# Embedding, local attention, then full attention beside a top-2 expert layer

A Trainium2 kernel in raw Bass, and a series of changes to it. Each change is traced through the code, then its result is given.

The kernel handles `B` = 4 sequences, the first three in a `Fori` loop on each engine and the last in an unrolled `row(B - 1, False)`, with the next sequence's local layer begun inside the current row. Queries and keys are split into three bf16 parts by the scalar, vector and gpsimd engines, and `sync` stores them to `scratch` and loads them back as the stacked rows of `QS` and `KS`. The tensor engine makes row scores in the two `SC` banks, from which the vector engine takes row maxima; it then makes scores in `ST` for the exponentials and products with `VS` in `OB`. The experts run in eight pairs of two matmul results in the `ST` banks, which `add_expert` weights by `comb` and adds to `y`, while the full layer's first row scores run beside them. Counting semaphores, with targets mostly formed by `at`, order the work between the engines.

## The inputs

The reference program's inputs, by name, type and shape:

~~~text
x: int32 [4, 512]
L0_tok_W: float32 [50257, 256]
L0_attn_Wq: float32 [256, 256]
L0_attn_bq: float32 [256]
L0_attn_Wk: float32 [256, 256]
L0_attn_bk: float32 [256]
L0_attn_Wv: float32 [256, 256]
L0_attn_bv: float32 [256]
L0_attn_Wo: float32 [256, 256]
L0_attn_bo: float32 [256]
L0_ffn_W_qkv: float32 [256, 768]
L0_ffn_b_qkv: float32 [768]
L0_ffn_W_gate: float32 [256, 8]
L0_ffn_b_gate: float32 [8]
L0_ffn_W_experts: float32 [8, 256, 256]
L0_ffn_b_experts: float32 [8, 256]
~~~

## The kernel

This version passes the check below. Parts that the changes do not touch are left out, as marked.

~~~python
from contextlib import ExitStack
import numpy as np
import concourse.bass as bass
from concourse import mybir
F32 = mybir.dt.float32
BF16 = mybir.dt.bfloat16
I32 = mybir.dt.int32
U32 = mybir.dt.uint32
ALU = mybir.AluOpType
ACT = mybir.ActivationFunctionType
AX = mybir.AxisListType
P = 128
B = 4
T = 512
NT = T // P
D = 256
NC = D // P
H = 16
HD = D // H
G = 4
GH = H // G
E = 8
TOP_K = 2
PARTS = 3
Q_PART = [0, 0, 1, 1, 0, 2]
K_PART = [0, 1, 0, 1, 2, 0]
NB = len(Q_PART)
SHIFT_ROW = NB * HD
KROWS = SHIFT_ROW + 2
VW = 32
UNITS = G * NT
LEAD = (7, 6)
EPS = 1e-5
NEG = -1.0e38
SCALE = float(HD) ** -0.5
TWO_ONES = float(np.array([0x3F803F80], np.uint32).view(np.float32)[0])
LOCAL, FULL = 0, 1
SMAX_TILES = (2, 4)
EXPS = (1, 2)
PAIRS = NT * E // 4
BESIDE = [0, 0, 0, 0, 4, 6, 6, 6, 2]
BIAS_PAIR = 2
FIRST_SHIFT = 2
def at(b, per_batch, k):
    return b * per_batch + k
def expert_bank(s):
    return 2 * (s // E) + s % 2, s % E // 2, (s + 2) % 4
def ahead_of(kind, b, u, more):
    head = u + LEAD[kind]
    if head < H:
        return [(kind, b, SMAX_TILES[kind] * head + i) for i in range(SMAX_TILES[kind])]
    if kind == FULL and more:
        first, end = (-(-SMAX_TILES[LOCAL] * LEAD[LOCAL] * (head - H + j) // LEAD[FULL]) for j in (0, 1))
        return [(LOCAL, b + 1, k) for k in range(first, end)]
    return []
def tower(nc, x, tok_w, wq, bq, wk, bk, wv, bv, wo, bo, wqkv, bqkv, wg, bg, wexp, bexp, out):
    with ExitStack() as ctx:
        def sb(name, shape, dt=F32):
            return ctx.enter_context(nc.sbuf_tensor(name, shape, dt))
        def sem(name):
            return ctx.enter_context(nc.semaphore(name))
        def both(name):
            return [sem(f"local_{name}"), sem(f"full_{name}")]
        ids = sb("ids", [P, B * NT], I32)
        h = sb("h", [P, B * NT, D])
# ... lines 66 to 83 left out
        QS = [sb(f"QS{k}", [P, H, T], BF16) for k in (0, 1)]
        KS = [sb(f"KS{k}", [P, H, T], BF16) for k in (0, 1)]
        VS = [sb(f"VS{k}", [P, NT, H, VW]) for k in (0, 1)]
        prob = sb("prob", [P, 2, GH, T])
        OT = sb("OT", [P, T])
        AO = xn[FULL]
        AOT = xT[FULL]
        AF = sb("AF", [P, NT, GH * HD])
# ... lines 92 to 118 left out
        SC = [ctx.enter_context(nc.psum_tensor(f"SC{i}", [P, T], F32)) for i in (0, 1)]
        ST = ctx.enter_context(nc.psum_tensor("ST", [P, 4, T], F32))
        OB = ctx.enter_context(nc.psum_tensor("OB", [P, T], F32))
        X = ctx.enter_context(nc.psum_tensor("X", [P, T], F32))
        X_bf = X[:, :].bitcast(BF16)
        ST_local = ST[:, :, :].rearrange("p a (i w) -> p (a i) w", i=2)
        xT_bank = [[SC[0][:, :], SC[1][:, :]], [ST[:, 0, :], ST[:, 1, :]]]
        qk_bank = [[SC[0][:, :], SC[1][:, :], ST[:, 2, :], ST[:, 3, :]], [ST[:, i, :] for i in (2, 3, 0, 1)]]
        scratch = [nc.dram_tensor(f"scratch{k}", [4, P, PARTS, T], BF16).ap() for k in (0, 1)]
        s_ids = sem("ids_loaded")
        s_first = sem("first_rows_gathered")
        s_gather = sem("other_rows_gathered")
        s_w = sem("qkv_weights_loaded")
        s_w2 = sem("other_weights_loaded")
        s_const = sem("constants_set")
        s_zero = sem("zeros_set")
        s_ones = sem("ones_set")
        s_stats = both("stats")
        s_join = both("halves_joined")
# ... lines 138 to 165 left out
        s_norm = both("group_normalised")
        s_hb = sem("bo_added")
        s_ao_ps = sem("AO_turned")
        s_ao = sem("AOT")
        s_wo_ps = sem("projected")
        s_h2 = sem("h2")
        s_gate_ps = sem("gate_in_psum")
        s_gs = sem("gate_steps")
        s_gexp = sem("gate_exp")
        s_comb = sem("comb")
        s_comb_ps = sem("comb_turned")
        s_combT = sem("combT")
        s_eb_ps = sem("expert_bias_in_psum")
        s_y0 = sem("y_begun")
        s_moe_ps = sem("expert_in_psum")
        s_moe = sem("expert_added")
        s_yadd = sem("attention_added")
        s_out = sem("output_written")
        GATE_STEPS = 9
        QK_LOADS, OTHER_LOADS = 9, 12
        block = ctx.enter_context(nc.Block())
        @block.sync
        def _(sp):
            sp.dma_start(ids[:, :], x).then_inc(s_ids, 16)
            for dst, src in ((w_q, wq), (w_k, wk), (w_v, wv)):
                sp.dma_start(dst[:, :, :], src.rearrange("(c p) n -> p c n", p=P)).then_inc(s_w, 16)
            for j, src in enumerate((bq, bk)):
                for c in range(NC):
                    sp.dma_start(qk_bias[LOCAL][:, j, c:c + 1], src[c * P:(c + 1) * P].unsqueeze(1)).then_inc(s_w, 16)
            for dst, src in ((v_bias[LOCAL], bv), (o_bias, bo)):
                sp.dma_start(dst[:, :], src.rearrange("(a n) -> a n", a=1).to_broadcast([P, D])).then_inc(s_w, 16)
            sp.dma_start(w_o[:, :, :], wo.rearrange("(c p) n -> p c n", p=P)).then_inc(s_w2, 16)
            sp.dma_start(w_qkv[:, :, :], wqkv.rearrange("(c p) n -> p c n", p=P)).then_inc(s_w2, 16)
            sp.dma_start(w_gate[:, :, :], wg.rearrange("(c p) n -> p c n", p=P)).then_inc(s_w2, 16)
            for c in range(NC):
                sp.dma_start(w_exp[:, c, :, :], wexp[:, c * P:(c + 1) * P, :].rearrange("e p n -> p e n"))\
                    .then_inc(s_w2, 16)
            for j in range(2):
                for c in range(NC):
                    sp.dma_start(qk_bias[FULL][:, j, c:c + 1], bqkv[j * D + c * P:j * D + (c + 1) * P].unsqueeze(1))\
                        .then_inc(s_w2, 16)
            sp.dma_start(v_bias[FULL][:, :], bqkv[2 * D:3 * D].rearrange("(a n) -> a n", a=1).to_broadcast([P, D]))\
                .then_inc(s_w2, 16)
            sp.dma_start(gate_bias[:, :], bg.rearrange("(a n) -> a n", a=1).to_broadcast([P, E])).then_inc(s_w2, 16)
            sp.dma_start(exp_bias[:, :], bexp).then_inc(s_w2, 16)
            def stack(kind, b):
                for m in range(NC):
                    for i in (2 * m, 2 * m + 1):
                        sp.wait_ge(s_part3[kind], at(b, 4, i + 1))
                        sp.dma_start(scratch[kind][i], parts[kind][:, i, :, :]).then_inc(s_written[kind], 16)
                    sp.wait_ge(s_written[kind], at(b, 64, 32 * (m + 1)))
                    for j in range(NB):
                        for tile, part, dst in ((2 * m, Q_PART[j], QS), (2 * m + 1, K_PART[j], KS)):
                            src = scratch[kind][tile, :, part, :].rearrange("(n r) t -> r n t", r=HD)
                            sp.dma_start(dst[kind][j * HD:(j + 1) * HD, m * 8:(m + 1) * 8, :], src)\
                                .then_inc(s_stacked[m][kind], 16)
            def shift_rows(kind, b, g):
                sp.wait_ge(s_shT[kind], at(b, G, g + 1))
                for j in range(2):
                    sp.dma_start(QS[kind][SHIFT_ROW + j:SHIFT_ROW + j + 1, g * GH:(g + 1) * GH, :],
                                 shiftT[kind][j * GH:(j + 1) * GH, :]).then_inc(s_shrow[kind], 16)
            out_v = out.rearrange("b (w p) d -> b p w d", p=P)
            def row(b, more):
                for g in range(1, G):
                    shift_rows(LOCAL, b, g)
                if more:
                    stack(LOCAL, b + 1)
                stack(FULL, b)
                for g in range(G):
                    shift_rows(FULL, b, g)
                if more:
                    shift_rows(LOCAL, b + 1, 0)
                sp.wait_ge(s_yadd, at(b, G, G))
                sp.dma_start(out_v[b], y[:, :, :]).then_inc(s_out, 16)
            stack(LOCAL, 0)
            shift_rows(LOCAL, 0, 0)
            with sp.Fori(0, B - 1) as b:
                row(b, True)
            row(B - 1, False)
            for kind in (LOCAL, FULL):
                sp.wait_ge(s_written[kind], at(B, 64, 0))
            sp.wait_ge(s_out, at(B, 16, 1))
        @block.gpsimd
        def _(pool):
            pool.memset(minus_half[:, :], -0.5).then_inc(s_zero, 1)
            pool.memset(eps[:, :], EPS).then_inc(s_zero, 1)
            pool.memset(ident[:, :], 0.0).then_inc(s_zero, 1)
            pool.memset(ident_bf[:, :], 0.0).then_inc(s_zero, 1)
            pool.memset(mask_q[:, :], 0.0).then_inc(s_zero, 1)
            pool.memset(mask_k[:, :], 0.0).then_inc(s_zero, 1)
            pool.memset(before[:, :, :], 1.0).then_inc(s_zero, 1)
            def gather(t):
                pool.indirect_dma_start(
                    h[:, t, :], None, tok_w,
                    bass.IndirectOffsetOnAxis(ap=ids[:, t:t + 1].bitcast(U32), axis=0),
                ).then_inc(s_first if t < NT else s_gather, 16)
            pool.wait_ge(s_ids, 16)
            for t in range(NT):
                gather(t)
            pool.wait_ge(s_zero, 7)
            for m in (ident, ident_bf):
                pool.affine_select(out=m[:, :], in_=m[:, :], compare_op=ALU.not_equal, fill=1.0, base=0,
# ... lines 268 to 274 left out
            def inv_std(kind, b):
                pool.wait_ge(s_mv[kind], at(b, 2, 2))
                pool.tensor_tensor(var_eps[:, :], var[kind][:, :], eps[:, :], ALU.add)\
                    .then_inc(s_eps[kind], 1)
                pool.wait_ge(s_eps[kind], at(b, 1, 1))
                pool.tensor_tensor(rstd[kind][:, :], var_eps[:, :], minus_half[:, :], ALU.pow)\
                    .then_inc(s_rstd[kind], 1)
            def third_part(kind, b, i):
                pool.wait_ge(s_part2[kind], at(b, 4, i + 1))
                pool.tensor_tensor(parts[kind][:, i, 2, :], rest[kind][:, i % 2, :], parts[kind][:, i, 1, :],
                                   ALU.subtract).then_inc(s_part3[kind], 1)
            def add_bo(b):
                pool.wait_ge(s_xn[LOCAL], at(b, NT, NT))
                for t in range(NT):
                    pool.tensor_tensor(h[:, b * NT + t, :], h[:, b * NT + t, :], o_bias[:, :], ALU.add)\
                        .then_inc(s_hb, 1)
            def row(b, more):
                if more:
                    inv_std(LOCAL, b + 1)
                    for i in (0, 1):
                        third_part(LOCAL, b + 1, i)
                inv_std(FULL, b)
                if more:
                    for i in (2, 3):
                        third_part(LOCAL, b + 1, i)
                for i in range(4):
                    third_part(FULL, b, i)
                if more:
                    add_bo(b + 1)
                for g in range(G):
                    pool.wait_ge(s_norm[FULL], at(b, G, g + 1))
                    pool.wait_ge(s_moe, at(b, NT * E, NT * E))
                    part = y[:, :, g * GH * HD:(g + 1) * GH * HD]
                    pool.tensor_tensor(part, part, AF[:, :, :], ALU.add).then_inc(s_yadd, 1)
            inv_std(LOCAL, 0)
            for i in range(4):
                third_part(LOCAL, 0, i)
            for t in range(NT, B * NT):
                gather(t)
            pool.wait_ge(s_w, 16 * QK_LOADS)
            add_bo(0)
            with pool.Fori(0, B - 1) as b:
                row(b, True)
            row(B - 1, False)
        @block.scalar
        def _(act):
            def first_part(kind, b, i):
                act.wait_ge(s_qk_ps[kind], at(b, 4, i + 1))
                act.activation(parts[kind][:, i, 0, :], qk_bank[kind][i], ACT.Identity,
                               bias=qk_bias[kind][:, i % 2, i // 2:i // 2 + 1]).then_inc(s_part1[kind], 1)
            def second_part(kind, b, i):
                act.wait_ge(s_rest[kind], at(b, 4, i + 1))
                act.copy(parts[kind][:, i, 1, :], rest[kind][:, i % 2, :]).then_inc(s_part2[kind], 1)
            def copy_AO(b, c):
                act.wait_ge(s_ao_ps, at(b, NC, c + 1))
                act.copy(AOT[:, c, :], ST[:, c, :]).then_inc(s_ao, 1)
# ... lines 331 to 342 left out
            def exps(kind, b, u):
# ... lines 344 to 348 left out
                for e in range(EXPS[kind]):
# ... lines 350 to 353 left out
                    else:
                        w = 2 * P if u % NT < NT - 1 else P
                        dst, src = prob[:, slot, :, 0:w], ST_local[:, 4 * slot:4 * slot + 4, 0:w]
                    act.activation(dst, src, ACT.Exp, scale=SCALE).then_inc(s_prob[kind], 1)
            def slots(kind, b, more):
                for u in range(UNITS):
                    exps(kind, b, u)
                    if u % 4 == 1 + kind and u < 12:
                        copy_shift(kind, b, u // 4 + 1)
                    if u == 14 and kind == FULL and more:
                        copy_shift(LOCAL, b + 1, 0)
                    if u % 4 == 0 and u > 0:
                        copy_OT(kind, b, u // 4 - 1)
                copy_OT(kind, b, G - 1)
            def row(b, more):
                slots(LOCAL, b, more)
                copy_AO(b, 0)
                if more:
                    first_part(LOCAL, b + 1, 0)
                    first_part(LOCAL, b + 1, 1)
                copy_AO(b, 1)
                if more:
                    second_part(LOCAL, b + 1, 0)
                    second_part(LOCAL, b + 1, 1)
                    first_part(LOCAL, b + 1, 2)
                    first_part(LOCAL, b + 1, 3)
                for c in range(NC):
                    act.wait_ge(s_xT_ps[FULL], at(b, NC, c + 1))
                    act.copy(xT[FULL][:, c, :], xT_bank[FULL][c]).then_inc(s_xT[FULL], 1)
                if more:
                    second_part(LOCAL, b + 1, 2)
                    second_part(LOCAL, b + 1, 3)
                act.wait_ge(s_gs, at(b, GATE_STEPS, 3))
                act.activation(gexp[:, :, :], logit[:, :, :], ACT.Exp).then_inc(s_gexp, 1)
                for m in range(NC):
                    first_part(FULL, b, 2 * m)
                    first_part(FULL, b, 2 * m + 1)
                    second_part(FULL, b, 2 * m)
                    second_part(FULL, b, 2 * m + 1)
                act.wait_ge(s_comb_ps, at(b, 1, 1))
                act.copy(combT[:, :], X[0:E, :]).then_inc(s_combT, 1)
                copy_shift(FULL, b, 0)
                slots(FULL, b, more)
            act.wait_ge(s_w, 16 * QK_LOADS)
            for m in range(NC):
                first_part(LOCAL, 0, 2 * m)
# ... lines 400 to 408 left out
        def _(dve):
            def row_stats(kind, b, t):
                src = h[:, b * NT + t, :] if kind == LOCAL else h2[:, t, :]
                dve.bn_stats(stats[:, t, :], src).then_inc(s_stats[kind], 1)
            def mean_var(kind, b):
                dve.wait_ge(s_stats[kind], at(b, NT, NT))
                mean_e, sq_e, mean_o, sq_o = (stats[:, :, j] for j in (1, 2, 4, 5))
                dve.tensor_tensor(apart[:, :], mean_e, mean_o, ALU.subtract).then_inc(s_join[kind], 1)
                dve.tensor_tensor(mean[kind][:, :], mean_e, mean_o, ALU.add).then_inc(s_join[kind], 1)
                dve.tensor_tensor(var[kind][:, :], sq_e, sq_o, ALU.add).then_inc(s_join[kind], 1)
                dve.wait_ge(s_join[kind], at(b, 4, 3))
                dve.scalar_tensor_tensor(out=apart[:, :], in0=apart[:, :], scalar=0.25, in1=apart[:, :],
                                         op0=ALU.mult, op1=ALU.mult).then_inc(s_join[kind], 1)
                dve.tensor_scalar(mean[kind][:, :], mean[kind][:, :], 0.5, None, ALU.mult).then_inc(s_mv[kind], 1)
                dve.wait_ge(s_join[kind], at(b, 4, 4))
                dve.scalar_tensor_tensor(out=var[kind][:, :], in0=var[kind][:, :], scalar=1.0 / D, in1=apart[:, :],
                                         op0=ALU.mult, op1=ALU.add).then_inc(s_mv[kind], 1)
# ... lines 426 to 431 left out
            def copy_x(b):
                for c in range(NC):
                    dve.wait_ge(s_xT_ps[LOCAL], at(b, NC, c + 1))
                    dve.tensor_copy(xT[LOCAL][:, c, :], xT_bank[LOCAL][c]).then_inc(s_xT[LOCAL], 1)
            def leave_rest(kind, b, i):
                dve.wait_ge(s_part1[kind], at(b, 4, i + 1))
                if i >= 2:
                    dve.wait_ge(s_part3[kind], at(b, 4, i - 1))
                dve.scalar_tensor_tensor(out=rest[kind][:, i % 2, :], in0=qk_bank[kind][i],
                                         scalar=qk_bias[kind][:, i % 2, i // 2:i // 2 + 1],
                                         in1=parts[kind][:, i, 0, :], op0=ALU.add, op1=ALU.subtract)\
                    .then_inc(s_rest[kind], 1)
            def store_v(kind, b, j):
                dve.wait_ge(s_v_ps[kind], at(b, 2, j + 1))
                dve.tensor_tensor(VS[kind][:, 2 * j:2 * j + 2, :, 0:HD],
                                  SC[j][:, :].rearrange("p (t n d) -> p t n d", t=2, n=H),
                                  v_bias[kind][:, :].rearrange("p (o n d) -> p o n d", o=1, n=H)
                                  .to_broadcast([P, 2, H, HD]), ALU.add).then_inc(s_v[kind], 1)
            def maxima(kind, b, k):
                n = SMAX_TILES[kind]
                head, i = k // n, k % n
                dve.wait_ge(s_sc_ps[kind], at(b, n * H, k + 1))
                if kind == FULL:
                    dve.tensor_reduce(neg_max[FULL][:, i, head:head + 1], SC[k % 2][:, :], AX.X, ALU.max,
                                      negate=True).then_inc(s_max[kind], 1)
                else:
                    dve.tensor_reduce(neg_max[LOCAL][:, 2 * i:2 * i + 2, head],
                                      SC[k % 2][:, :].rearrange("p (w k) -> p w k", w=2), AX.X, ALU.max,
                                      negate=True).then_inc(s_max[kind], 1)
                if (k + 1) % (n * GH) == 0:
                    g = head // GH
                    own = neg_max[kind][:, :, g * GH:(g + 1) * GH]
                    dve.wait_ge(s_max[kind], at(b, n * H, k + 1))
                    if g > 0:
                        dve.wait_ge(s_shT_ps[kind], at(b, G, g))
                    dve.tensor_copy(shift[kind][:, :, 0:GH], own).then_inc(s_sh1[kind], 1)
                    dve.wait_ge(s_sh1[kind], at(b, G, g + 1))
                    dve.tensor_tensor(shift[kind][:, :, GH:2 * GH], own, shift[kind][:, :, 0:GH], ALU.subtract)\
                        .then_inc(s_sh[kind], 1)
            def normalise(kind, b, g):
                dve.wait_ge(s_OT_ps[kind], at(b, G, g + 1))
                o = X[:, :].rearrange("p (t i v) -> p t i v", t=NT, i=GH)
                dve.reciprocal(rden[:, :, :], o[:, :, :, HD]).then_inc(s_rden[kind], 1)
                dve.wait_ge(s_rden[kind], at(b, G, g + 1))
                if kind == FULL and g > 0:
                    dve.wait_ge(s_yadd, at(b, G, g))
                dst = AF[:, :, :] if kind == FULL else AO[:, :, g * GH * HD:(g + 1) * GH * HD]
                for t in range(NT):
                    last = dve.tensor_tensor(dst[:, t, :].rearrange("p (i d) -> p i d", i=GH), o[:, t, :, 0:HD],
                                             rden[:, t, :].unsqueeze(2).to_broadcast([P, GH, HD]), ALU.mult)
                last.then_inc(s_norm[kind], 1)
            def slots(kind, b, more):
                for u in range(UNITS):
                    if u % 4 == 2 - 2 * kind and u >= 6:
                        normalise(kind, b, u // 4 - 1 - kind)
                    for step in ahead_of(kind, b, u, more):
                        maxima(*step)
                    if kind == LOCAL and more and u == 9:
                        for t in range(NT):
                            row_stats(LOCAL, b + 1, t)
                        mean_var(LOCAL, b + 1)
                    if kind == LOCAL and more and u == 11:
                        norm_apply(LOCAL, b + 1)
                    if kind == LOCAL and more and u == 13:
                        copy_x(b + 1)
                for g in range(G - 1 - kind, G):
                    normalise(kind, b, g)
            def gate_step(b, ins, k):
                ins.then_inc(s_gs, 1)
                dve.wait_ge(s_gs, at(b, GATE_STEPS, k))
            def gate_logits(b):
                def step(ins, k):
                    gate_step(b, ins, k)
                dve.wait_ge(s_gate_ps, at(b, 1, 1))
                step(dve.tensor_tensor(logit[:, :, :], X[:, 0:NT * E].rearrange("p (t e) -> p t e", t=NT),
                                       gate_bias[:, :].unsqueeze(1).to_broadcast([P, NT, E]), ALU.add), 1)
                step(dve.tensor_reduce(neg_top[:, :], logit[:, :, :], AX.X, ALU.max, negate=True), 2)
                step(dve.tensor_tensor(logit[:, :, :], logit[:, :, :],
                                       neg_top[:, :].unsqueeze(2).to_broadcast([P, NT, E]), ALU.add), 3)
            def gate_weights(b):
                def step(ins, k):
                    gate_step(b, ins, k)
# ... lines 514 to 516 left out
                by_e = gexp[:, :, :].unsqueeze(3).to_broadcast([P, NT, E, E])
                by_j = gexp[:, :, :].unsqueeze(2).to_broadcast([P, NT, E, E])
                dve.tensor_tensor(above[:, :, :, :], by_j, by_e, ALU.is_gt)
                step(dve.tensor_tensor(equal[:, :, :, :], by_j, by_e, ALU.is_equal), 5)
                step(dve.tensor_tensor(equal[:, :, :, :], equal[:, :, :, :],
                                       before[:, :, :].unsqueeze(1).to_broadcast([P, NT, E, E]), ALU.mult), 6)
                step(dve.tensor_tensor(above[:, :, :, :], above[:, :, :, :], equal[:, :, :, :], ALU.add), 7)
                step(dve.tensor_reduce(rank[:, :, :], above[:, :, :, :], AX.X, ALU.add), 8)
                step(dve.scalar_tensor_tensor(out=rank[:, :, :], in0=rank[:, :, :], scalar=TOP_K - 0.5,
                                              in1=gexp[:, :, :], op0=ALU.is_lt, op1=ALU.mult), 9)
                dve.tensor_tensor(comb[:, :, :], rank[:, :, :],
                                  grec[:, :].unsqueeze(2).to_broadcast([P, NT, E]), ALU.mult).then_inc(s_comb, 1)
            def add_biases(b, n):
                dve.wait_ge(s_moe, at(b, NT * E, n))
                for j in range(2):
                    dve.wait_ge(s_eb_ps, at(b, 2, j + 1))
                    src = (OB, X)[j][:, :].rearrange("p (t n) -> p t n", t=2)
                    dve.tensor_tensor(y[:, 2 * j:2 * j + 2, :], src, y[:, 2 * j:2 * j + 2, :], ALU.add)\
                        .then_inc(s_y0, 1)
            def add_expert(b, n):
                s = 2 * (n // 4) + n % 2
                t, j, bank = expert_bank(s)
                e = 2 * j + n % 4 // 2
                if n % 4 < 2:
                    dve.wait_ge(s_moe_ps, at(b, NT * E // 2, s + 1))
                if n == 0:
                    dve.wait_ge(s_comb, at(b, 1, 1))
                elif n == 4 * BIAS_PAIR:
                    dve.wait_ge(s_y0, at(b, 2, 2))
                elif n % (2 * E) >= 2:
                    dve.wait_ge(s_moe, at(b, NT * E, n - 1))
                dve.scalar_tensor_tensor(out=y[:, t, :], in0=ST[:, bank, (e % 2) * D:(e % 2 + 1) * D],
                                         scalar=comb[:, t, e:e + 1], in1=y[:, t, :],
                                         op0=ALU.mult, op1=ALU.add).then_inc(s_moe, 1)
            def row(b, more):
                slots(LOCAL, b, more)
                if more:
                    leave_rest(LOCAL, b + 1, 0)
                    leave_rest(LOCAL, b + 1, 1)
                dve.wait_ge(s_hb, at(b, NT, NT))
                dve.wait_ge(s_out, at(b, 16, 1))
                for j in range(2):
                    dve.wait_ge(s_wo_ps, at(b, 2, j + 1))
                    dve.tensor_tensor(h2[:, 2 * j:2 * j + 2, :],
                                      ST[:, j, :].rearrange("p (t n) -> p t n", t=2),
                                      h[:, bass.ds(b * NT + 2 * j, 2), :], ALU.add).then_inc(s_h2, 1)
                    dve.wait_ge(s_h2, at(b, 2, j + 1))
                    row_stats(FULL, b, 2 * j)
                    row_stats(FULL, b, 2 * j + 1)
                mean_var(FULL, b)
                if more:
                    store_v(LOCAL, b + 1, 0)
                norm_apply(FULL, b)
                if more:
                    leave_rest(LOCAL, b + 1, 2)
                    leave_rest(LOCAL, b + 1, 3)
                    store_v(LOCAL, b + 1, 1)
                gate_logits(b)
                for i in range(4):
                    leave_rest(FULL, b, i)
                gate_weights(b)
                for j in range(2):
                    store_v(FULL, b, j)
                k = 0
                for q in range(PAIRS + 1):
                    if q == BIAS_PAIR + 1:
                        add_biases(b, 4 * (q - 1))
                    adds = range(4 * (q - 1), 4 * q) if q > 0 else range(0)
                    for i in range(max(len(adds), BESIDE[q])):
                        if q == PAIRS and i < len(adds):
                            add_expert(b, adds[i])
                        if i < BESIDE[q] and q < PAIRS:
                            maxima(FULL, b, k)
                            k += 1
                        if q < PAIRS and i < len(adds):
                            add_expert(b, adds[i])
                for i in range(BESIDE[PAIRS]):
                    maxima(FULL, b, k)
                    k += 1
                slots(FULL, b, more)
            def set_ones(k):
                dve.memset(KS[k][SHIFT_ROW:KROWS, :, :].bitcast(F32), TWO_ONES).then_inc(s_ones, 1)
                dve.memset(VS[k][:, :, :, HD + 1:VW], 0.0).then_inc(s_ones, 1)
                dve.memset(VS[k][:, :, :, HD:HD + 1], 1.0).then_inc(s_ones, 1)
            dve.memset(apart[:, :], 0.0).then_inc(s_out, 1)
            set_ones(LOCAL)
# ... lines 603 to 607 left out
            copy_x(0)
            dve.wait_ge(s_w, 16 * QK_LOADS)
            for i in range(4):
                leave_rest(LOCAL, 0, i)
            for j in range(2):
                store_v(LOCAL, 0, j)
            set_ones(FULL)
            for k in range(LEAD[LOCAL] * SMAX_TILES[LOCAL]):
                maxima(LOCAL, 0, k)
            dve.wait_ge(s_gather, 16 * NT * (B - 1))
            dve.wait_ge(s_w2, 16 * OTHER_LOADS)
            with dve.Fori(0, B - 1) as b:
                row(b, True)
            row(B - 1, False)
        @block.tensor
        def _(pe):
# ... lines 624 to 639 left out
            def project_v(kind, b, j):
                if kind == LOCAL:
                    pe.wait_ge(s_rest[LOCAL], at(b, 4, j + 1))
                for t in (2 * j, 2 * j + 1):
                    for c in range(NC):
                        w = w_v[:, c, :] if kind == LOCAL else w_qkv[:, c, 2 * D:3 * D]
                        mm = pe.matmul(SC[j][:, (t % 2) * D:(t % 2 + 1) * D], xT[kind][:, c, t * P:(t + 1) * P], w,
                                       start=(c == 0), stop=(c == NC - 1))
                mm.then_inc(s_v_ps[kind], 1)
            def row_scores(kind, b, k):
                n = SMAX_TILES[kind]
                head, i = k // n, k % n
                if k >= 2:
                    pe.wait_ge(s_max[kind], at(b, n * H, k - 1))
                elif kind == FULL:
                    pe.wait_ge(s_v[FULL], at(b, 2, 2))
                elif isinstance(b, int) and b == 0:
                    pe.wait_ge(s_v[LOCAL], 2)
                else:
                    pe.wait_ge(s_max[FULL], at(b - 1, 4 * H, 4 * H))
                if head % 8 == 0 and i == 0:
                    pe.wait_ge(s_stacked[head // 8][kind], at(b, 16 * 2 * NB, 16 * 2 * NB))
                bank = SC[k % 2]
                if kind == FULL:
                    pe.matmul(bank[:, :], QS[FULL][0:SHIFT_ROW, head, i * P:(i + 1) * P], KS[FULL][0:SHIFT_ROW, head, :],
                              start=True, stop=True).then_inc(s_sc_ps[FULL], 1)
                    return
                for w in (2 * i, 2 * i + 1):
                    q = QS[LOCAL][0:SHIFT_ROW, head, w * P:(w + 1) * P]
                    o = (w % 2) * 2 * P
                    if w > 0:
                        pe.matmul(bank[:, o:o + 2 * P], q, KS[LOCAL][0:SHIFT_ROW, head, (w - 1) * P:(w + 1) * P],
                                  start=(w % 2 == 0), stop=False, skip_group_check=True)
                    else:
                        for j in range(2):
                            pe.matmul(bank[:, j * P:(j + 1) * P], q, KS[LOCAL][0:SHIFT_ROW, head, 0:P],
                                      start=(j == 0), stop=False, skip_group_check=True)
                        pe.matmul(bank[:, 0:P], ident_bf[:, :], mask_q[:, :], start=False, stop=False,
                                  skip_group_check=True)
                    mm = pe.matmul(bank[:, o + P:o + 2 * P], ident_bf[:, :], mask_q[:, :], start=False,
                                   stop=(w % 2 == 1), skip_group_check=True)
                mm.then_inc(s_sc_ps[LOCAL], 1)
            def turn_shift(kind, b, g):
                pe.wait_ge(s_sh[kind], at(b, G, g + 1))
                for t in range(NT):
                    mm = pe.transpose(X_bf[0:2 * GH, t * P:(t + 1) * P], shift[kind][:, t, :], ident_bf[:, :])
                mm.then_inc(s_shT_ps[kind], 1)
            def scores(kind, b, u, e):
                g, kt = u // NT, u % NT
                if kt == 0 and e == 0:
                    pe.wait_ge(s_shrow[kind], at(b, 32 * G, 32 * (g + 1)))
                keys = slice(kt * P, (kt + 1) * P)
                if kind == FULL:
                    if u > 0:
                        pe.wait_ge(s_prob[FULL], at(b, 2 * UNITS, 2 * (u - 1) + e + 1))
                    else:
                        pe.wait_ge(s_moe, at(b, NT * E, NT * E))
                    for i in (2 * e, 2 * e + 1):
                        head = g * GH + i
                        mm = pe.matmul(ST[:, i, :], KS[FULL][0:KROWS, head, keys], QS[FULL][0:KROWS, head, :],
                                       start=True, stop=True)
                    mm.then_inc(s_st_ps[FULL], 1)
                    return
                if u >= 2:
                    pe.wait_ge(s_prob[LOCAL], at(b, UNITS, u - 1))
                w = 2 * P if kt < NT - 1 else P
                for i in range(GH):
                    head = g * GH + i
                    bank = ST_local[:, 4 * (u % 2) + i, :]
                    pe.matmul(bank[:, 0:w], KS[LOCAL][0:KROWS, head, keys], QS[LOCAL][0:KROWS, head, kt * P:kt * P + w],
                              start=(i % 2 == 0), stop=False, skip_group_check=True)
                    mm = pe.matmul(bank[:, 0:P], ident_bf[:, :], mask_k[:, :], start=False, stop=(i % 2 == 1),
                                   skip_group_check=True)
                mm.then_inc(s_st_ps[LOCAL], 1)
            def times_v(kind, b, u, half=0):
                g, kt = u // NT, u % NT
                pe.wait_ge(s_prob[kind], at(b, EXPS[kind] * UNITS, EXPS[kind] * (u + 1)))
                if u == 0:
                    pe.wait_ge(s_v[kind], at(b, 2, 2))
                if kt == 0:
                    if g > 0:
                        pe.wait_ge(s_OT[kind], at(b, G, g))
                    elif kind == FULL:
                        pe.wait_ge(s_y0, at(b, 2, 1))
                w = 2 * P if kt < NT - 1 else P
                columns = slice(half * 2 * P, (half + 1) * 2 * P) if kind == FULL else slice(kt * P, kt * P + w)
                source = columns if kind == FULL else slice(0, w)
                for i in range(GH):
                    mm = pe.matmul(OB[VW * i:VW * (i + 1), columns], VS[kind][:, kt, g * GH + i, :],
                                   prob[:, u % 2, i, source], start=(kt == 0 and half == 0),
                                   stop=(kt == NT - 1), skip_group_check=True)
                if kind == LOCAL or half == 1:
                    mm.then_inc(s_pv[kind], 1)
            def turn_O(kind, b, g):
# ... lines 734 to 737 left out
            def slots(kind, b, more):
                for u in range(UNITS):
                    ahead = ahead_of(kind, b, u, more)
                    quarters = [ahead[i * len(ahead) // 4:(i + 1) * len(ahead) // 4] for i in range(4)]
                    if kind == FULL:
                        scores(kind, b, u, 0)
                        for step in quarters[0]:
                            row_scores(*step)
                        scores(kind, b, u, 1)
                        for step in quarters[1]:
                            row_scores(*step)
                    else:
                        if u > 0:
                            scores(kind, b, u, 0)
                        for step in quarters[0] + quarters[1]:
                            row_scores(*step)
                    if u % 4 == 1 + kind and u < 12:
                        pe.wait_ge(s_shT[kind], at(b, G, u // 4 + 1))
                        if u // 4 == 2:
                            pe.wait_ge(s_norm[kind], at(b, G, 1))
                        turn_shift(kind, b, u // 4 + 1)
                    if u == 14 and kind == FULL and more:
                        pe.wait_ge(s_norm[FULL], at(b, G, 2))
                        turn_shift(LOCAL, b + 1, 0)
                    if u == 15 and kind == FULL:
                        turn_O_in(kind, b, u, more)
                    if u > 0:
                        times_v(kind, b, u - 1)
                    for step in quarters[2]:
                        row_scores(*step)
                    if u > 0 and kind == FULL:
                        times_v(kind, b, u - 1, 1)
                    for step in quarters[3]:
                        row_scores(*step)
                    if u % 4 == 1 + 2 * kind and u >= 5 and u < 15:
                        turn_O_in(kind, b, u, more)
                    if kind == LOCAL and more and u == 12:
                        turn_x(LOCAL, b + 1)
                    if kind == LOCAL and more and u == 14:
                        project_qk(LOCAL, b + 1, 0)
                for half in range(1 + kind):
                    times_v(kind, b, UNITS - 1, half)
            def turn_O_in(kind, b, u, more):
                if u < 12:
                    pe.wait_ge(s_shT[kind], at(b, G, u // 4 + 2))
                elif kind == FULL and more:
                    pe.wait_ge(s_shT[LOCAL], at(b + 1, G, 1))
                else:
                    pe.wait_ge(s_norm[kind], at(b, G, 2))
                turn_O(kind, b, u // 4 - 1)
            def last_group(kind, b):
                pe.wait_ge(s_norm[kind], at(b, G, G - 1))
                turn_O(kind, b, G - 1)
            def turn_AO(b, c):
                pe.wait_ge(s_norm[LOCAL], at(b, G, 2 * (c + 1)))
                for t in range(NT):
                    mm = pe.transpose(ST[:, c, t * P:(t + 1) * P], AO[:, t, c * P:(c + 1) * P], ident[:, :])
                mm.then_inc(s_ao_ps, 1)
            def two_experts(b, s, c):
                t, j, bank = expert_bank(s)
                if c == 0 and s < 4:
                    pe.wait_ge(s_rest[FULL], at(b, 4, s + 1))
                elif c == 0:
                    pe.wait_ge(s_moe, at(b, NT * E, 4 * (s // 2 - 2) + 3 + s % 2))
                mm = pe.matmul(ST[:, bank, :], xT[FULL][:, c, t * P:(t + 1) * P], w_exp[:, c, 2 * j:2 * j + 2, :],
                               start=(c == 0), stop=(c == NC - 1))
                if c == NC - 1:
                    mm.then_inc(s_moe_ps, 1)
            def row(b, more):
# ... lines 807 to 833 left out
                if more:
                    pe.wait_ge(s_rest[LOCAL], at(b + 1, 4, 4))
                for i in range(4):
                    project_qk(FULL, b, i)
# ... lines 838 to 842 left out
                for q in range(PAIRS + 1):
                    for i in range(4):
                        if q < PAIRS:
                            two_experts(b, 2 * q + i // 2, i % 2)
                        for _ in range(BESIDE[q] * i // 4, BESIDE[q] * (i + 1) // 4):
                            row_scores(FULL, b, k)
                            k += 1
                            if k == GH * SMAX_TILES[FULL] + FIRST_SHIFT:
                                pe.wait_ge(s_y0, at(b, 2, 2))
                                turn_shift(FULL, b, 0)
                    if q == BIAS_PAIR - 1:
                        pe.wait_ge(s_comb, at(b, 1, 1))
                        for t in range(NT):
                            mm = pe.transpose(X[0:E, t * P:(t + 1) * P], comb[:, t, :], ident[:, :])
                        mm.then_inc(s_comb_ps, 1)
                    if q == BIAS_PAIR:
                        pe.wait_ge(s_combT, at(b, 1, 1))
                        for j in range(2):
# ... lines 861 to 868 left out
            pe.wait_ge(s_const, 5)
            pe.wait_ge(s_w, 16 * QK_LOADS)
            turn_x(LOCAL, 0)
            for i in range(4):
# ... lines 873 to 875 left out
            for k in range(LEAD[LOCAL] * SMAX_TILES[LOCAL]):
                row_scores(LOCAL, 0, k)
                if k + 1 == GH * SMAX_TILES[LOCAL] + FIRST_SHIFT:
                    turn_shift(LOCAL, 0, 0)
            pe.wait_ge(s_rest[LOCAL], 4)
            pe.wait_ge(s_ones, 6)
            pe.wait_ge(s_w2, 16 * OTHER_LOADS)
# ... lines 883 to 886 left out
_INS = ['x', 'L0_tok_W', 'L0_attn_Wq', 'L0_attn_bq', 'L0_attn_Wk', 'L0_attn_bk', 'L0_attn_Wv', 'L0_attn_bv',
        'L0_attn_Wo', 'L0_attn_bo', 'L0_ffn_W_qkv', 'L0_ffn_b_qkv', 'L0_ffn_W_gate', 'L0_ffn_b_gate',
        'L0_ffn_W_experts', 'L0_ffn_b_experts']
def kernel(**inputs):
# ... lines 891 to 894 left out
    for name in _INS:
# ... lines 896 to 900 left out
        args.append(nc.dram_tensor(f"in_{name}", a.shape, mybir.dt.from_np(a.dtype), kind="ExternalInput").ap())
    out = nc.dram_tensor("out", (B, T, D), F32, kind="ExternalOutput").ap()
# ... lines 903 to 906 left out
~~~

## The check

Each version is built for the chip and then run in the instruction-level simulator with its race detector on. The run must end, and the outputs must be finite and agree with the reference within bounds. A version can fail by a data race (a PSUM bank conflict among them), a semaphore race, a deadlock, NaN or inf, wrong values, a read of memory that it has not written, or a refusal by the build. The simulator fills memory that was never written with NaN and refuses most reads of bytes that still belong to an earlier tile.

## Change 1, to the kernel above

~~~diff
--- before.py
+++ after.py
@@ -291,12 +291,9 @@
             def row(b, more):
                 if more:
                     inv_std(LOCAL, b + 1)
-                    for i in (0, 1):
+                    for i in range(4):
                         third_part(LOCAL, b + 1, i)
                 inv_std(FULL, b)
-                if more:
-                    for i in (2, 3):
-                        third_part(LOCAL, b + 1, i)
                 for i in range(4):
                     third_part(FULL, b, i)
                 if more:
@@ -539,9 +536,7 @@
                 e = 2 * j + n % 4 // 2
                 if n % 4 < 2:
                     dve.wait_ge(s_moe_ps, at(b, NT * E // 2, s + 1))
-                if n == 0:
-                    dve.wait_ge(s_comb, at(b, 1, 1))
-                elif n == 4 * BIAS_PAIR:
+                if n == 4 * BIAS_PAIR:
                     dve.wait_ge(s_y0, at(b, 2, 2))
                 elif n % (2 * E) >= 2:
                     dve.wait_ge(s_moe, at(b, NT * E, n - 1))
~~~

The change makes the `gpsimd` `row` run all four `third_part(LOCAL, b + 1, i)` calls before `inv_std(FULL, b)`, and drops `add_expert`'s wait on `s_comb`. Two things are to be checked: whether `s_part2[LOCAL]` can reach its count for the last tiles before `inv_std(FULL, b)` runs, and whether the write of `comb` is still ordered before the first `add_expert` reads it.

In trip 0, `third_part(LOCAL, b + 1, i)` at i = 2 waits for `s_part2[LOCAL]` at `at(b, 4, i + 1)`, which is 7 for sequence 1. The scalar engine has raised it to 6: four for sequence 0, and two by `second_part(LOCAL, b + 1, 0)` and `second_part(LOCAL, b + 1, 1)`. The seventh needs `s_rest[LOCAL]` at 7, which `leave_rest(LOCAL, b + 1, 2)` raises.

On the vector engine that call stands behind `norm_apply(FULL, b)`, which applies `rstd[FULL]`. Only `inv_std(FULL, b)` writes it and raises `s_rstd[FULL]`, and it now stands behind the blocked `third_part`. So `s_rstd[FULL]` stays 0: gpsimd needs a part from scalar, scalar needs `s_rest[LOCAL]` from vector, and vector needs `rstd[FULL]` from gpsimd.

`gate_weights` ends by writing `comb`. With the wait gone, no semaphore orders that write before the read `scalar=comb[:, t, e:e + 1]`; only two `store_v` calls lie between, and the Trainium skill's VectorE page measured one intervening instruction to be enough on the chip. This loss is never met, since `gate_weights` follows `norm_apply(FULL, b)`. The row stops in a deadlock.

Verdict: it deadlocks.

Result: the version deadlocked.

~~~text
DeadlockException: Deadlock detected!
simulate(): machine quiescent with 49 timeline(s) still parked — deadlock:
  core 0 I-1442: parked on SemWait { wait: SyncWait { sync_type: semaphore, id: 117, ant_name: Some("full_rstd"), wait_mode: sem_ge_reg, wait_value: None, wait_reg: Some("DVE_tmp_1306") }, receive_overhead_ns: 7 }
  core 0 I-1443: parked on DeviceAcquire { device: Engine { engine: DVE, component: WAIT_STAGE }, role: OTHER, parts: DeviceParts { mask: 65535, mode: 0 } }
  core 0 I-1444: parked on DeviceAcquire { device: Engine { engine: DVE, component: WAIT_STAGE }, role: OTHER, parts: DeviceParts { mask: 65535, mode: 0 } }
  core 0 I-1445: parked on DeviceAcquire { device: Engine { engine: DVE, component: WAIT_STAGE }, role: OTHER, parts: DeviceParts { mask: 65535, mode: 0 } }
[cut]
~~~

## Change 2, to the kernel above

~~~diff
--- before.py
+++ after.py
@@ -22,9 +22,8 @@
 E = 8
 TOP_K = 2
 PARTS = 3
-Q_PART = [0, 0, 1, 1, 0, 2]
-K_PART = [0, 1, 0, 1, 2, 0]
-NB = len(Q_PART)
+K_OF_Q = (3, 2, 1)
+NB = sum(K_OF_Q)
 SHIFT_ROW = NB * HD
 KROWS = SHIFT_ROW + 2
 VW = 32
@@ -124,7 +123,7 @@
         ST_local = ST[:, :, :].rearrange("p a (i w) -> p (a i) w", i=2)
         xT_bank = [[SC[0][:, :], SC[1][:, :]], [ST[:, 0, :], ST[:, 1, :]]]
         qk_bank = [[SC[0][:, :], SC[1][:, :], ST[:, 2, :], ST[:, 3, :]], [ST[:, i, :] for i in (2, 3, 0, 1)]]
-        scratch = [nc.dram_tensor(f"scratch{k}", [4, P, PARTS, T], BF16).ap() for k in (0, 1)]
+        scratch = [nc.dram_tensor(f"scratch{k}", [4, HD, PARTS, 8, T], BF16).ap() for k in (0, 1)]
         s_ids = sem("ids_loaded")
         s_first = sem("first_rows_gathered")
         s_gather = sem("other_rows_gathered")
@@ -183,6 +182,7 @@
         s_out = sem("output_written")
         GATE_STEPS = 9
         QK_LOADS, OTHER_LOADS = 9, 12
+        STACK_LOADS = 16 * 2 * PARTS
         block = ctx.enter_context(nc.Block())
         @block.sync
         def _(sp):
@@ -208,17 +208,21 @@
                 .then_inc(s_w2, 16)
             sp.dma_start(gate_bias[:, :], bg.rearrange("(a n) -> a n", a=1).to_broadcast([P, E])).then_inc(s_w2, 16)
             sp.dma_start(exp_bias[:, :], bexp).then_inc(s_w2, 16)
-            def stack(kind, b):
-                for m in range(NC):
-                    for i in (2 * m, 2 * m + 1):
-                        sp.wait_ge(s_part3[kind], at(b, 4, i + 1))
-                        sp.dma_start(scratch[kind][i], parts[kind][:, i, :, :]).then_inc(s_written[kind], 16)
-                    sp.wait_ge(s_written[kind], at(b, 64, 32 * (m + 1)))
-                    for j in range(NB):
-                        for tile, part, dst in ((2 * m, Q_PART[j], QS), (2 * m + 1, K_PART[j], KS)):
-                            src = scratch[kind][tile, :, part, :].rearrange("(n r) t -> r n t", r=HD)
-                            sp.dma_start(dst[kind][j * HD:(j + 1) * HD, m * 8:(m + 1) * 8, :], src)\
-                                .then_inc(s_stacked[m][kind], 16)
+            def stack(kind, b, m):
+                for i in (2 * m, 2 * m + 1):
+                    for a, s_part in enumerate((s_part1, s_part2, s_part3)):
+                        sp.wait_ge(s_part[kind], at(b, 4, i + 1))
+                        sp.dma_start(scratch[kind][i, :, a].rearrange("r n t -> n r t"), parts[kind][:, i, a, :])\
+                            .then_inc(s_written[kind], 16)
+                sp.wait_ge(s_written[kind], at(b, 64 * PARTS, 32 * PARTS * (m + 1)))
+                heads, at_row = slice(8 * m, 8 * (m + 1)), 0
+                for a, n in enumerate(K_OF_Q):
+                    rows = slice(at_row, at_row + n * HD)
+                    at_row += n * HD
+                    q, k = (scratch[kind][2 * m + j].rearrange("r a n t -> r a (n t)") for j in (0, 1))
+                    for dst, src in ((QS, q[:, a:a + 1].to_broadcast([HD, n, 8 * T])), (KS, k[:, 0:n])):
+                        sp.dma_start(dst[kind][rows, heads, :].rearrange("r n t -> r (n t)"), src)\
+                            .then_inc(s_stacked[m][kind], 16)
             def shift_rows(kind, b, g):
                 sp.wait_ge(s_shT[kind], at(b, G, g + 1))
                 for j in range(2):
@@ -229,21 +233,25 @@
                 for g in range(1, G):
                     shift_rows(LOCAL, b, g)
                 if more:
-                    stack(LOCAL, b + 1)
-                stack(FULL, b)
+                    stack(LOCAL, b + 1, 0)
+                for m in range(NC):
+                    stack(FULL, b, m)
+                if more:
+                    stack(LOCAL, b + 1, 1)
                 for g in range(G):
                     shift_rows(FULL, b, g)
                 if more:
                     shift_rows(LOCAL, b + 1, 0)
                 sp.wait_ge(s_yadd, at(b, G, G))
                 sp.dma_start(out_v[b], y[:, :, :]).then_inc(s_out, 16)
-            stack(LOCAL, 0)
+            for m in range(NC):
+                stack(LOCAL, 0, m)
             shift_rows(LOCAL, 0, 0)
             with sp.Fori(0, B - 1) as b:
                 row(b, True)
             row(B - 1, False)
             for kind in (LOCAL, FULL):
-                sp.wait_ge(s_written[kind], at(B, 64, 0))
+                sp.wait_ge(s_written[kind], at(B, 64 * PARTS, 0))
             sp.wait_ge(s_out, at(B, 16, 1))
         @block.gpsimd
         def _(pool):
@@ -583,16 +591,11 @@
                         add_biases(b, 4 * (q - 1))
                     adds = range(4 * (q - 1), 4 * q) if q > 0 else range(0)
                     for i in range(max(len(adds), BESIDE[q])):
-                        if q == PAIRS and i < len(adds):
+                        if i < len(adds):
                             add_expert(b, adds[i])
-                        if i < BESIDE[q] and q < PAIRS:
+                        if i < BESIDE[q]:
                             maxima(FULL, b, k)
                             k += 1
-                        if q < PAIRS and i < len(adds):
-                            add_expert(b, adds[i])
-                for i in range(BESIDE[PAIRS]):
-                    maxima(FULL, b, k)
-                    k += 1
                 slots(FULL, b, more)
             def set_ones(k):
                 dve.memset(KS[k][SHIFT_ROW:KROWS, :, :].bitcast(F32), TWO_ONES).then_inc(s_ones, 1)
@@ -658,7 +661,7 @@
                 else:
                     pe.wait_ge(s_max[FULL], at(b - 1, 4 * H, 4 * H))
                 if head % 8 == 0 and i == 0:
-                    pe.wait_ge(s_stacked[head // 8][kind], at(b, 16 * 2 * NB, 16 * 2 * NB))
+                    pe.wait_ge(s_stacked[head // 8][kind], at(b, STACK_LOADS, STACK_LOADS))
                 bank = SC[k % 2]
                 if kind == FULL:
                     pe.matmul(bank[:, :], QS[FULL][0:SHIFT_ROW, head, i * P:(i + 1) * P], KS[FULL][0:SHIFT_ROW, head, :],
~~~

The change stores each part to a re-laid-out `scratch` separately, loads `QS` and `KS` with fewer DMAs, reorders `stack` calls, and puts `add_expert` before `maxima`. Two things are to be checked: whether every row of `QS` meets the `KS` row of the same head element and intended part, and whether `sync`'s new order of waits in `row` can always be satisfied.

Partition n * 16 + r of `parts` holds element r of head n. The store into `scratch[kind][i, :, a].rearrange("r n t -> n r t")` walks n, then r, so it lands at [r, a, n, t]. For part a with n = `K_OF_Q[a]`, both loads walk r and then n entries: row `at_row` + r * n + j of `QS` gets query part a of element r, and the same row of `KS` gets key part j of element r. The blocks fill 48 + 32 + 16 = 96 rows, which is `SHIFT_ROW`, with the same six part pairs as `Q_PART` and `K_PART`. Six stores and six loads per m give 96 each, matching `32 * PARTS` and `STACK_LOADS`.

`stack(LOCAL, b + 1, 1)` now follows both `stack(FULL, b, m)`. Gpsimd issues `third_part` for local tiles 2 and 3 before the full tiles, and `third_part` waits only for `s_part2`. The first reader of `s_stacked[1][LOCAL]` is head 8; full `slots` prefetch local heads 0 to 6 only, so that reader comes in the next row. Every wait of `sync` can be met.

Verdict: it passes the check.

Result: the version passed the check.

## Change 3, on top of change 2

~~~diff
--- before.py
+++ after.py
@@ -37,13 +37,13 @@
 SMAX_TILES = (2, 4)
 EXPS = (1, 2)
 PAIRS = NT * E // 4
-BESIDE = [0, 0, 0, 0, 4, 6, 6, 6, 2]
+BESIDE = [0, 0, 4, 4, 4, 5, 5, 2, 0]
 BIAS_PAIR = 2
 FIRST_SHIFT = 2
 def at(b, per_batch, k):
     return b * per_batch + k
 def expert_bank(s):
-    return 2 * (s // E) + s % 2, s % E // 2, (s + 2) % 4
+    return 2 * (s // E) + s % 2, s % E // 2, s % 4
 def ahead_of(kind, b, u, more):
     head = u + LEAD[kind]
     if head < H:
@@ -175,7 +175,7 @@
         s_comb_ps = sem("comb_turned")
         s_combT = sem("combT")
         s_eb_ps = sem("expert_bias_in_psum")
-        s_y0 = sem("y_begun")
+        s_yb = sem("biases_added")
         s_moe_ps = sem("expert_in_psum")
         s_moe = sem("expert_added")
         s_yadd = sem("attention_added")
@@ -317,10 +317,11 @@
             inv_std(LOCAL, 0)
             for i in range(4):
                 third_part(LOCAL, 0, i)
+            pool.wait_ge(s_w, 16 * QK_LOADS)
+            add_bo(0)
+            pool.wait_ge(s_stacked[1][LOCAL], STACK_LOADS)
             for t in range(NT, B * NT):
                 gather(t)
-            pool.wait_ge(s_w, 16 * QK_LOADS)
-            add_bo(0)
             with pool.Fori(0, B - 1) as b:
                 row(b, True)
             row(B - 1, False)
@@ -495,6 +496,7 @@
                     for step in ahead_of(kind, b, u, more):
                         maxima(*step)
                     if kind == LOCAL and more and u == 9:
+                        dve.wait_ge(s_gather, 16 * NT * (B - 1))
                         for t in range(NT):
                             row_stats(LOCAL, b + 1, t)
                         mean_var(LOCAL, b + 1)
@@ -540,19 +542,21 @@
                     dve.wait_ge(s_eb_ps, at(b, 2, j + 1))
                     src = (OB, X)[j][:, :].rearrange("p (t n) -> p t n", t=2)
                     dve.tensor_tensor(y[:, 2 * j:2 * j + 2, :], src, y[:, 2 * j:2 * j + 2, :], ALU.add)\
-                        .then_inc(s_y0, 1)
+                        .then_inc(s_yb, 1)
             def add_expert(b, n):
-                s = 2 * (n // 4) + n % 2
+                last_pair = n >= 4 * (PAIRS - 1)
+                turn, half = (n % 4 // 2, n % 2) if last_pair else (n % 2, n % 4 // 2)
+                s = 2 * (n // 4) + turn
                 t, j, bank = expert_bank(s)
-                e = 2 * j + n % 4 // 2
-                if n % 4 < 2:
+                e = 2 * j + half
+                if half == 0:
                     dve.wait_ge(s_moe_ps, at(b, NT * E // 2, s + 1))
                 if n == 0:
                     dve.wait_ge(s_comb, at(b, 1, 1))
                 elif n == 4 * BIAS_PAIR:
-                    dve.wait_ge(s_y0, at(b, 2, 2))
+                    dve.wait_ge(s_yb, at(b, 2, 2))
                 elif n % (2 * E) >= 2:
-                    dve.wait_ge(s_moe, at(b, NT * E, n - 1))
+                    dve.wait_ge(s_moe, at(b, NT * E, n if last_pair and half == 1 else n - 1))
                 dve.scalar_tensor_tensor(out=y[:, t, :], in0=ST[:, bank, (e % 2) * D:(e % 2 + 1) * D],
                                          scalar=comb[:, t, e:e + 1], in1=y[:, t, :],
                                          op0=ALU.mult, op1=ALU.add).then_inc(s_moe, 1)
@@ -617,7 +621,6 @@
             set_ones(FULL)
             for k in range(LEAD[LOCAL] * SMAX_TILES[LOCAL]):
                 maxima(LOCAL, 0, k)
-            dve.wait_ge(s_gather, 16 * NT * (B - 1))
             dve.wait_ge(s_w2, 16 * OTHER_LOADS)
             with dve.Fori(0, B - 1) as b:
                 row(b, True)
@@ -696,7 +699,7 @@
                     if u > 0:
                         pe.wait_ge(s_prob[FULL], at(b, 2 * UNITS, 2 * (u - 1) + e + 1))
                     else:
-                        pe.wait_ge(s_moe, at(b, NT * E, NT * E))
+                        pe.wait_ge(s_moe, at(b, NT * E, NT * E - 4 + 4 * e))
                     for i in (2 * e, 2 * e + 1):
                         head = g * GH + i
                         mm = pe.matmul(ST[:, i, :], KS[FULL][0:KROWS, head, keys], QS[FULL][0:KROWS, head, :],
@@ -723,7 +726,7 @@
                     if g > 0:
                         pe.wait_ge(s_OT[kind], at(b, G, g))
                     elif kind == FULL:
-                        pe.wait_ge(s_y0, at(b, 2, 1))
+                        pe.wait_ge(s_yb, at(b, 2, 1))
                 w = 2 * P if kt < NT - 1 else P
                 columns = slice(half * 2 * P, (half + 1) * 2 * P) if kind == FULL else slice(kt * P, kt * P + w)
                 source = columns if kind == FULL else slice(0, w)
@@ -798,9 +801,9 @@
                 mm.then_inc(s_ao_ps, 1)
             def two_experts(b, s, c):
                 t, j, bank = expert_bank(s)
-                if c == 0 and s < 4:
-                    pe.wait_ge(s_rest[FULL], at(b, 4, s + 1))
-                elif c == 0:
+                if c == 0 and s == 0:
+                    pe.wait_ge(s_rest[FULL], at(b, 4, 4))
+                elif c == 0 and s >= 4:
                     pe.wait_ge(s_moe, at(b, NT * E, 4 * (s // 2 - 2) + 3 + s % 2))
                 mm = pe.matmul(ST[:, bank, :], xT[FULL][:, c, t * P:(t + 1) * P], w_exp[:, c, 2 * j:2 * j + 2, :],
                                start=(c == 0), stop=(c == NC - 1))
@@ -851,7 +854,7 @@
                             row_scores(FULL, b, k)
                             k += 1
                             if k == GH * SMAX_TILES[FULL] + FIRST_SHIFT:
-                                pe.wait_ge(s_y0, at(b, 2, 2))
+                                pe.wait_ge(s_yb, at(b, 2, 2))
                                 turn_shift(FULL, b, 0)
                     if q == BIAS_PAIR - 1:
                         pe.wait_ge(s_comb, at(b, 1, 1))
~~~

The change moves row scores earlier, renumbers expert banks, reorders the last pair's additions, splits the wait before the first full `scores`, and delays the later gathers. Two things are to be checked: whether `s_moe` at `NT * E - 4 + 4 * e` guarantees that the `ST` banks being overwritten have been read, and whether every read of later rows of `h` follows the `s_gather` wait.

With `s % 4`, pair 6 (s = 12, 13) uses `ST` banks 0 and 1, and pair 7 (s = 14, 15) banks 2 and 3. Additions 24 to 27 read the first two, 28 to 31 the last two. The full `scores` at u = 0 waits for 28 before writing banks 0 and 1, and for 32 before banks 2 and 3. The Trainium skill's PSUM page calls the VectorE queue strict FIFO, so 28 counts additions 0 to 27. In the last pair, addition 29 waits for 29 and 31 for 31, so each follows the addition to the same `y[:, t, :]`. At s = 0 the wait for all four `s_rest[FULL]` frees every bank.

Twelve later gathers raise `s_gather` to 192. The vector engine waits for 192 at u == 9, ahead of `row_stats(LOCAL, b + 1, t)`; `add_bo(b + 1)` follows `s_xn[LOCAL]`, and the `h2` sum of trip 0 reads rows 0 to 3. Gpsimd's new wait for `s_stacked[1][LOCAL]` needs, of gpsimd's own work, only calls that it has already issued, the last of them `third_part`. Both places hold.

Verdict: it passes the check.

Result: the version passed the check.

## Change 4, on top of change 3

~~~diff
--- before.py
+++ after.py
@@ -37,7 +37,7 @@
 SMAX_TILES = (2, 4)
 EXPS = (1, 2)
 PAIRS = NT * E // 4
-BESIDE = [0, 0, 4, 4, 4, 5, 5, 2, 0]
+BESIDE = [0, 4, 4, 4, 4, 4, 4, 0, 0]
 BIAS_PAIR = 2
 FIRST_SHIFT = 2
 def at(b, per_batch, k):
@@ -251,7 +251,7 @@
                 row(b, True)
             row(B - 1, False)
             for kind in (LOCAL, FULL):
-                sp.wait_ge(s_written[kind], at(B, 64 * PARTS, 0))
+                sp.wait_ge(s_written[kind], at(B, 64, 0))
             sp.wait_ge(s_out, at(B, 16, 1))
         @block.gpsimd
         def _(pool):
@@ -317,11 +317,10 @@
             inv_std(LOCAL, 0)
             for i in range(4):
                 third_part(LOCAL, 0, i)
+            for t in range(NT, B * NT):
+                gather(t)
             pool.wait_ge(s_w, 16 * QK_LOADS)
             add_bo(0)
-            pool.wait_ge(s_stacked[1][LOCAL], STACK_LOADS)
-            for t in range(NT, B * NT):
-                gather(t)
             with pool.Fori(0, B - 1) as b:
                 row(b, True)
             row(B - 1, False)
~~~

The change starts the full row scores at pair 1, lowers the final `s_written` target to `at(B, 64, 0)`, and issues the later gathers before `add_bo(0)`. Two things are to be checked: whether all `scratch` writes are known complete before the kernel ends, and whether `row_scores` and `maxima` at the earlier pairs leave tensor and vector engines no circular wait.

Each sequence makes 12 stores per kind, raising `s_written[kind]` by 192, so four sequences give 768. The closing target is now 256. Inside `stack`, however, `sync` waits for `at(b, 64 * PARTS, 32 * PARTS * (m + 1))` before it loads; with b = 3 and m = 1 that is 576 + 192 = 768. The local kind meets it in row 2 and the full kind in the last row. Since 768 is the total, every store has landed before `sync` reaches its closing waits.

`BESIDE` sums to 24, `LEAD[FULL]` times four. At pair q the tensor engine waits for additions of pair q - 2, which the vector engine makes in its turn q - 1, and for the maximum k - 2. The vector engine in turn q needs results of pair q - 1 and row scores of pair q. At k = 18, in pair 5, `turn_shift` needs maximum 15 from turn 4 and `s_yb` from turn 3. Each wait points backwards, so no circle forms. The earlier gathers write rows 4 to 15 of `h`, while `add_bo(0)` touches rows 0 to 3.

Verdict: it passes the check.

Result: the version passed the check.

## Change 5, on top of change 3

~~~diff
--- before.py
+++ after.py
@@ -37,7 +37,7 @@
 SMAX_TILES = (2, 4)
 EXPS = (1, 2)
 PAIRS = NT * E // 4
-BESIDE = [0, 0, 4, 4, 4, 5, 5, 2, 0]
+BESIDE = [0, 0, 4, 4, 4, 4, 4, 4, 0]
 BIAS_PAIR = 2
 FIRST_SHIFT = 2
 def at(b, per_batch, k):
@@ -595,11 +595,16 @@
                         add_biases(b, 4 * (q - 1))
                     adds = range(4 * (q - 1), 4 * q) if q > 0 else range(0)
                     for i in range(max(len(adds), BESIDE[q])):
-                        if i < len(adds):
+                        if q == PAIRS and i < len(adds):
                             add_expert(b, adds[i])
-                        if i < BESIDE[q]:
+                        if i < BESIDE[q] and q < PAIRS:
                             maxima(FULL, b, k)
                             k += 1
+                        if q < PAIRS and i < len(adds):
+                            add_expert(b, adds[i])
+                for i in range(BESIDE[PAIRS]):
+                    maxima(FULL, b, k)
+                    k += 1
                 slots(FULL, b, more)
             def set_ones(k):
                 dve.memset(KS[k][SHIFT_ROW:KROWS, :, :].bitcast(F32), TWO_ONES).then_inc(s_ones, 1)
@@ -621,6 +626,7 @@
             set_ones(FULL)
             for k in range(LEAD[LOCAL] * SMAX_TILES[LOCAL]):
                 maxima(LOCAL, 0, k)
+            dve.wait_ge(s_gather, 16 * NT * (B - 1))
             dve.wait_ge(s_w2, 16 * OTHER_LOADS)
             with dve.Fori(0, B - 1) as b:
                 row(b, True)
~~~

The change respreads `BESIDE`, puts `maxima` before `add_expert` for all but the last pair, and adds an `s_gather` wait before the vector loop. Two things are to be checked: whether each `maxima` and `add_expert` can get its tensor-engine result without that engine waiting on a later vector step, and whether `s_gather` can reach its target before the vector loop starts.

`BESIDE` puts four row scores beside each of pairs 2 to 7, 24 in all, so turn q handles k = 4(q - 2) + i. `maxima` needs row score k of the tensor engine's pair q. That engine's `two_experts` waits there reach `s_moe` at 4(q - 1), additions which the vector engine made in turn q - 1, and its `row_scores` waits for maximum k - 2. `add_expert` in turn q reads results of pair q - 1. In turn 8 only additions 28 to 31 remain, fed by pair 7. `turn_shift` at k = 18, in pair 6, needs maximum 15 from turn 5 and `s_yb` from turn 3. No wait reaches a later vector step.

The new wait asks `s_gather` for 16 * 4 * 3 = 192, the sum of 12 gathers. Gpsimd issues them after `s_stacked[1][LOCAL]` reaches 96, raised by `stack(LOCAL, 0, m)` before `sync` enters its loop. That stack needs the parts of sequence 0, whose `leave_rest(LOCAL, 0, i)` calls stand before the new vector wait, as does `copy_x(0)`. The target is reached without the loop.

Verdict: it passes the check.

Result: the version passed the check.
